# A change to a kernel

A Trainium2 kernel in Tile. Each change is traced through the code before it is run; then its result is given, and at the end why.

## The inputs

From the reference program:

~~~python
kernel_name = 'mk_adj_resnorm_d2_adj_512_b29884'
def setup_inputs(seed: int = 0):
    np.random.seed(seed)
    _w = jnp.asarray
    def _rec_inputs():
        import jax
        import jax.numpy as jnp
        _gk = jax.random.key(seed)
        x = -0.0005207 + 1.001 * jax.random.normal(jax.random.fold_in(_gk, 1), (4096, 512), jnp.float32)
        _a = jax.random.bernoulli(jax.random.fold_in(_gk, 2), 0.0078125, (4096, 4096))
        _af = _a.astype(jnp.float32)
        adj = _af
        return x, adj
    x, adj = _rec_inputs()
    def _L0_gnn_setup():
        import jax, jax.numpy as jnp
        import numpy as np
        N = 4096
        IN = 512
        D = 128
        H = 4
        SLOPE = 0.2
        NEG = -1e+30
        key = jax.random.key(seed)
        ks = jax.random.split(key, 8)
        stdv = 1.0 / np.sqrt(H * D)
        inputs = jax.random.normal(ks[0], (N, IN), jnp.float32)
        adjacency = jax.random.randint(ks[1], (N, N), 0, 2).astype(jnp.float32)
        weight = jax.random.uniform(ks[2], (IN, H * D), jnp.float32, -stdv, stdv)
        weight_u = jax.random.uniform(ks[3], (H, D, 1), jnp.float32, -1.0, 1.0)
        weight_v = jax.random.uniform(ks[4], (H, D, 1), jnp.float32, -1.0, 1.0)
        bias = jax.random.uniform(ks[5], (1, H * D), jnp.float32, -stdv, stdv)
        proj_w = jax.random.normal(ks[6], (IN, H * D), jnp.float32) * 0.02
        proj_b = jnp.zeros((H * D,), jnp.float32)
        return {'inputs': inputs, 'adjacency': adjacency, 'weight': weight, 'weight_u': weight_u, 'weight_v': weight_v, 'bias': bias, 'proj_w': proj_w, 'proj_b': proj_b}
    _L0_gnn_all = _L0_gnn_setup()
    _L0_gnn_in = {k: v for k, v in _L0_gnn_all.items() if k in ('weight', 'weight_u', 'weight_v', 'bias', 'proj_w', 'proj_b', )}
    del _L0_gnn_all
    def _L1_gnn_setup():
        import jax, jax.numpy as jnp
        import numpy as np
        N = 4096
        INPUT_DIM = 512
        KEY_DIM = 64
        OUT_DIM = 512
        N_HEADS = 8
        IDENTITY_BIAS = 0.01
        MASK_VAL = 1e+16
        def _xavier(key, shape, gain=np.sqrt(2.0)):
            std = gain * np.sqrt(2.0 / (shape[-2] + shape[-1]))
            return jax.random.normal(key, shape, dtype=jnp.float32) * np.float32(std)
        key = jax.random.key(seed)
        kx, ka, kk, kq, kv, ko = jax.random.split(key, 6)
        node_matrix = jax.random.normal(kx, (N, INPUT_DIM), dtype=jnp.float32)
        adjacency_matrix = jax.random.bernoulli(ka, 0.01, (N, N)).astype(jnp.float32)
        Wks = _xavier(kk, (N_HEADS, INPUT_DIM, KEY_DIM))
        Wqs = _xavier(kq, (N_HEADS, INPUT_DIM, KEY_DIM))
        Wvs = _xavier(kv, (N_HEADS, INPUT_DIM, KEY_DIM))
        Wo = _xavier(ko, (N_HEADS, KEY_DIM, OUT_DIM))
        return {'node_matrix': node_matrix, 'adjacency_matrix': adjacency_matrix, 'Wks': Wks, 'Wqs': Wqs, 'Wvs': Wvs, 'Wo': Wo}
    _L1_gnn_all = _L1_gnn_setup()
    _L1_gnn_in = {k: v for k, v in _L1_gnn_all.items() if k in ('Wks', 'Wqs', 'Wvs', 'Wo', )}
    del _L1_gnn_all
    return {
        "x": x,
        "adj": adj,
        "L0_gnn_weight": _L0_gnn_in["weight"],
        "L0_gnn_weight_u": _L0_gnn_in["weight_u"],
        "L0_gnn_weight_v": _L0_gnn_in["weight_v"],
        "L0_gnn_bias": _L0_gnn_in["bias"],
        "L0_gnn_proj_w": _L0_gnn_in["proj_w"],
        "L0_gnn_proj_b": _L0_gnn_in["proj_b"],
        "L1_gnn_Wks": _L1_gnn_in["Wks"],
        "L1_gnn_Wqs": _L1_gnn_in["Wqs"],
        "L1_gnn_Wvs": _L1_gnn_in["Wvs"],
        "L1_gnn_Wo": _L1_gnn_in["Wo"],
    }
~~~

## The kernel

This version passes the check below. Parts that the changes do not touch are left out, as marked.

~~~python
from contextlib import ExitStack
import concourse.bass as bass
import concourse.tile as tile
from concourse import mybir
from concourse.masks import make_identity
from concourse._compat import with_exitstack
F32 = mybir.dt.float32
BF16 = mybir.dt.bfloat16
I32 = mybir.dt.int32
F8 = mybir.dt.float8e4
AF = mybir.ActivationFunctionType
ALU = mybir.AluOpType
AX = mybir.AxisListType
DRAM = bass.MemoryType.DRAM
PSUM = bass.MemoryType.PSUM
P = 128
EPS = 1e-5
NEG = -1e30
SLOPE = 0.2
MASK_VAL = 1e16
IDENTITY_BIAS = 0.01
LOWEST = -3.0e38
F_MAX = 40.0
SUM_MIN = 1e-20
SUM_MAX = 1e30
class Later:
    def __init__(self):
        self.n = 0
        self.todo = []
    def at(self, steps, fn):
        self.todo.append((self.n + steps, fn))
    def step(self):
        self.n += 1
        due = [fn for n, fn in self.todo if n <= self.n]
        self.todo = [(n, fn) for n, fn in self.todo if n > self.n]
        for fn in due:
            fn()
    def flush(self):
        while self.todo:
            self.step()
# ... lines 41 to 57 left out
):
    nc = tc.nc
    N, D = x.shape
    H0, D0, _ = weight_u.shape
    H1, _, KD = wks.shape
    NT = N // P
    NG = NT // 4
    KC = D // P
    PW = 1024
    NP = N // PW
    BT = PW // P
    LA = 6
    HP = P // KD
    const = ctx.enter_context(tc.tile_pool(name="gconst", bufs=1))
    small = ctx.enter_context(tc.tile_pool(name="gsmall", bufs=3))
    dram = ctx.enter_context(tc.tile_pool(name="gdram", bufs=1, space=DRAM))
    ident = const.tile([P, P], F32, name="ident")
    make_identity(nc, ident)
    minus_half = const.tile([P, 1], F32, name="minus_half")
    nc.gpsimd.memset(minus_half, -0.5)
    base_d = [dram.tile([P, D], F32, name=f"base_d{i}") for i in range(NT)]
    x1_d = [dram.tile([P, D], F32, name=f"x1_d{i}") for i in range(NT)]
    q_d = [dram.tile([P, KC, 4, P], F32, name=f"q_d{g}") for g in range(NG)]
    def rows(src, g):
        return src[g * 4 * P:(g + 1) * 4 * P, :].rearrange("(t p) d -> p t d", p=P)
    def on_all_partitions(src, n):
        return bass.AP(tensor=src.tensor, offset=src.offset, ap=[[0, P], [1, n]])
    def layernorm(dst, y):
        st = small.tile([P, 6], F32, name="bn_st")
        nc.vector.bn_stats(st, y)
        mv = small.tile([P, 2], F32, name="bn_mv")
        nc.vector.bn_aggr(mv, st)
        ve = small.tile([P, 1], F32, name="bn_ve")
        nc.gpsimd.tensor_scalar(ve, mv[:, 1:2], EPS, None, op0=ALU.add)
        rs = small.tile([P, 1], F32, name="bn_rs")
        nc.gpsimd.tensor_tensor(rs, ve, minus_half, op=ALU.pow)
        nc.vector.tensor_scalar(dst, y, mv[:, 0:1], rs, op0=ALU.subtract, op1=ALU.mult)
    def transpose_group(dst, src, psum, tag):
        for c in range(KC):
            p = psum.tile([P, 4, P], F32, name=tag)
            for t in range(4):
                nc.tensor.transpose(p[:, t, :], src[:, t, c * P:(c + 1) * P], ident)
            if c % 2:
                nc.vector.tensor_copy(dst[:, c, :], p.rearrange("p t r -> p (t r)"))
            else:
                nc.scalar.activation(dst[:, c, :], p.rearrange("p t r -> p (t r)"), AF.Copy)
    def attention(heads, width, values, front, finish, ring, work, psum, copy_engine):
        pending = []
        state = {}
        def drain():
            if pending:
                pending.pop(0)()
        def products(i, h, c, k, pt):
            def go():
                o = state[i]["o"]
                for b in range(4):
                    j = c * BT + k * 4 + b
                    nc.tensor.matmul(o[:, h * width:(h + 1) * width], pt[:, b, :],
                                     values[:, j, h * width:(h + 1) * width],
                                     start=(j == 0), stop=(j == NT - 1))
                if h == heads - 1 and j == NT - 1:
                    s = state.pop(i)
                    finish(i, s["o"], s["nm"], s["sums"])
            return go
        def back(i, h, c):
            s = state[i]
            if h == 0 and c == 0:
                s["o"] = psum.tile([P, heads * width], F32, name="o_ps", bufs=1)
# ... lines 126 to 128 left out
            for k in range(BT // 4):
                p = psum.tile([P, 4, P], F32, name="t_ps", bufs=2)
# ... lines 131 to 133 left out
                pt = work.tile([P, 4, P], F32, name="pt", bufs=3)
# ... lines 135 to 141 left out
        for n in range(len(steps) + LA):
            if n < len(steps):
                i, h, c = steps[n]
                if h == 0 and c == 0:
                    state[i] = {
                        "nm": small.tile([P, heads], F32, name="nm"),
                        "sums": small.tile([P, heads, NP], F32, name="sums"),
                    }
                if c == 0:
                    mx = small.tile([P, NP], F32, name="mx")
                z = ring.tile([P, PW], F32, name="z")
# ... lines 153 to 161 left out
    def one_over_sums(sums, heads):
        total = small.tile([P, heads], F32, name="total")
        nc.vector.tensor_reduce(total, sums, AX.X, ALU.add)
        rinv = small.tile([P, heads], F32, name="rinv")
        nc.vector.reciprocal(rinv, total)
        return rinv
    with tc.tile_pool(name="l0", bufs=1) as l0:
        support = l0.tile([P, NT, D], F32, name="support")
        f1_b = l0.tile([P, H0, N], F32, name="f1_b")
        f2 = l0.tile([P, NT, H0], F32, name="f2")
        with tc.tile_pool(name="l0s", bufs=2) as sp, \
                tc.tile_pool(name="l0sp", bufs=2, space=PSUM) as ps:
            w_sb = sp.tile([P, KC, D], F32, name="w_sb", bufs=1)
            pw_sb = sp.tile([P, KC, D], F32, name="pw_sb", bufs=1)
            uv = sp.tile([P, 2, D], F32, name="uv", bufs=1)
            bb = sp.tile([P, 2, D], F32, name="bb", bufs=1)
            xs = {}
            def load_x(g):
                xs[g] = sp.tile([P, 4, D], F32, name="x_sb")
                nc.sync.dma_start(xs[g], rows(x, g))
# ... lines 182 to 189 left out
            for g in range(NG):
# ... lines 191 to 193 left out
                xT = sp.tile([P, KC, 4 * P], F32, name="xT")
                transpose_group(xT, xg, ps, "t_ps")
                f1 = sp.tile([P, 4, H0], F32, name="f1")
                for t in range(4):
                    i = 4 * g + t
                    s_ps = ps.tile([P, D], F32, name="s_ps")
# ... lines 200 to 202 left out
                    b_ps = ps.tile([P, D], F32, name="b_ps")
# ... lines 204 to 207 left out
                    for k, f in ((0, f1[:, t, :]), (1, f2[:, i, :])):
                        prod = sp.tile([P, H0, D0], F32, name="prod")
# ... lines 210 to 212 left out
                    base = sp.tile([P, D], F32, name="base")
# ... lines 214 to 216 left out
                for h in range(H0):
                    p = ps.tile([P, 4, P], F32, name="f_ps")
# ... lines 219 to 223 left out
        with tc.tile_pool(name="l0w", bufs=2) as wp, \
                tc.tile_pool(name="l0r", bufs=LA + 2) as ring, \
                tc.tile_pool(name="l0p", bufs=1, space=PSUM) as ps:
            adjs = {}
            bases = {}
            def load_adj(i, c):
                adjs[i, c] = wp.tile([P, PW], F32, name="adj_sb", bufs=NP + 1)
                nc.sync.dma_start(adjs[i, c], adj[i * P:(i + 1) * P, c * PW:(c + 1) * PW])
            def front0(i, h, c, z, m):
                if i == 0 and h == 0:
                    load_adj(0, c)
                if h == 1 and c == 0:
                    bases[i] = wp.tile([P, D], F32, name="y0")
# ... lines 237 to 242 left out
                pen = wp.tile([P, PW], F32, name="pen")
# ... lines 244 to 249 left out
            def finish0(i, o, nm, sums):
                rinv = one_over_sums(sums, H0)
                nc.vector.scalar_tensor_tensor(rinv, nm, -NEG, rinv, op0=ALU.not_equal,
                                               op1=ALU.mult)
                agg = wp.tile([P, H0, D0], F32, name="agg", bufs=1)
                nc.vector.tensor_mul(agg, o.rearrange("p (h d) -> p h d", h=H0),
                                     rinv[:, :, None].to_broadcast([P, H0, D0]))
                y = bases.pop(i)
                nc.vector.tensor_add(y, y, agg.rearrange("p h d -> p (h d)"))
                layernorm(y, y)
                nc.sync.dma_start(x1_d[i], y)
            attention(H0, D0, support, front0, finish0, ring, wp, ps, lambda k: "scalar")
    with tc.tile_pool(name="l1", bufs=1) as l1:
        kT = l1.tile([P, KC, N], F32, name="kT")
        v = l1.tile([P, NT, D], F32, name="v")
        wo_sb = l1.tile([P, KC, D], F32, name="wo_sb")
        nc.scalar.dma_start(wo_sb, wo.rearrange("(c a) k e -> (a k) c e", a=HP))
        with tc.tile_pool(name="l1s", bufs=2) as sp, \
                tc.tile_pool(name="l1sp", bufs=2, space=PSUM) as ps:
            w3 = {}
            for name, src in (("wk", wks), ("wv", wvs), ("wq", wqs)):
                w3[name] = sp.tile([P, KC, H1, KD], F32, name=name, bufs=1)
# ... lines 272 to 276 left out
            def load_x1(g):
                x1s[g] = sp.tile([P, 4, D], F32, name="x1_sb")
                for t in range(4):
                    nc.sync.dma_start(x1s[g][:, t, :], x1_d[4 * g + t])
            load_x1(0)
            for g in range(NG):
                if g + 1 < NG:
                    load_x1(g + 1)
                xT = sp.tile([P, KC, 4 * P], F32, name="x1T", bufs=1)
                transpose_group(xT, x1s.pop(g), ps, "t_ps")
                qg = sp.tile([P, KC, 4 * P], F32, name="q_sb", bufs=1)
                for m in range(KC):
                    k_ps = ps.tile([P, 4 * P], F32, name="k_ps")
# ... lines 290 to 293 left out
                    q_ps = ps.tile([P, 4 * P], F32, name="q_ps")
# ... lines 295 to 299 left out
                for t in range(4):
                    v_ps = ps.tile([P, D], F32, name="v_ps")
# ... lines 302 to 305 left out
        with tc.tile_pool(name="l1w", bufs=2) as wp, \
                tc.tile_pool(name="l1r", bufs=LA + 2) as ring, \
                tc.tile_pool(name="l1p", bufs=1, space=PSUM) as ps:
# ... lines 309 to 311 left out
            def load_q(i):
                qs[i] = wp.tile([P, KC, P], F32, name="qT")
                nc.sync.dma_start(qs[i], q_d[i // 4][:, :, i % 4, :])
            def load_pen(i, c):
                a = wp.tile([P, PW], F32, name="pen_sb", bufs=NP + 1)
                nc.sync.dma_start(a, adj[i * P:(i + 1) * P, c * PW:(c + 1) * PW])
                d = i * P - c * PW
                diag = 0 <= d < PW
                if diag:
                    nc.vector.tensor_tensor(a[:, d:d + P], a[:, d:d + P], ident, op=ALU.max)
                nc.gpsimd.tensor_scalar(a, a, -1.0, MASK_VAL, op0=ALU.add, op1=ALU.mult)
                if diag:
                    nc.vector.scalar_tensor_tensor(a[:, d:d + P], ident, IDENTITY_BIAS,
                                                   a[:, d:d + P], op0=ALU.mult, op1=ALU.add)
                pens[i, c] = a
            def front1(i, h, c, z, m):
# ... lines 328 to 331 left out
                if h == 1 and c == 0:
                    x1t[i] = wp.tile([P, D], F32, name="y1")
# ... lines 334 to 337 left out
                s_ps = ps.tile([P, PW], F32, name="s_ps", bufs=2)
# ... lines 339 to 348 left out
            def finish1(i, o, nm, sums):
                rinv = one_over_sums(sums, H1)
                o_sb = wp.tile([P, H1, KD], F32, name="o_sb", bufs=1)
# ... lines 352 to 354 left out
                t_ps = ps.tile([P, KC, P], F32, name="m_ps")
                for c in range(KC):
                    nc.tensor.transpose(t_ps[:, c, :], flat[:, c * P:(c + 1) * P], ident)
                oT = wp.tile([P, KC, P], F32, name="oT", bufs=1)
                nc.vector.tensor_copy(oT, t_ps)
                y_ps = ps.tile([P, D], F32, name="m_ps")
# ... lines 361 to 386 left out
):
    nc = tc.nc
    N, D = x.shape
    H0, D0, _ = weight_u.shape
    H1, _, KD = wks.shape
    NT = N // P
    G = 512
    NG = N // G
    GT = G // P
    KC = D // P
    HP = P // KD
    NP1 = H1 // HP
    CH = 8
    NCH = NT // CH
    W0 = D0 + 1
    W = 1024
    NW = N // W
    WT = W // P
    CJ = 4
    NCJ = NT // CJ
    BK = 3
    MS = 64
    MA = 32
    ctx.enter_context(tc.manual_schedule())
    main = ctx.enter_context(ExitStack())
    const = main.enter_context(tc.tile_pool(name="const", bufs=1))
    small = main.enter_context(tc.tile_pool(name="small", bufs=6))
    dram = main.enter_context(tc.tile_pool(name="dram", bufs=1, space=DRAM))
    ident = const.tile([P, P], F32, name="ident")
    make_identity(nc, ident)
    minus_half = const.tile([P, 1], F32, name="minus_half")
    nc.gpsimd.memset(minus_half, -0.5)
    ones = const.tile([P, KD], F32, name="ones")
    nc.gpsimd.memset(ones, 1.0)
    ident_e = const.tile([P, P], F32, name="ident_e")
    nc.vector.tensor_scalar(ident_e, ident, 1.0100501670841679, None, op0=ALU.mult)
    most = const.tile([P, NG * NP1], F32, name="most")
    total = const.tile([P, NG * NP1], F32, name="total")
    base_d = [dram.tile([P, D], F32, name=f"base_d{i}") for i in range(NT)]
    x1_d = [dram.tile([P, D], F32, name=f"x1_d{i}") for i in range(NT)]
    sup_d = [dram.tile([P, NT, W0], F32, name=f"sup_d{h}") for h in range(H0)]
    fr_d = [dram.tile([2, H0, W], F32, name=f"fr_d{w}") for w in range(NW)]
    adj_d = [[dram.tile([W, CJ * P], BF16, name=f"adj_d{w}_{c}") for c in range(NCJ)]
             for w in range(NW)]
    x1T_d = [dram.tile([P, KC, G], F32, name=f"x1T_d{g}") for g in range(NG)]
    k_d = [[dram.tile([P, 2, G], F32, name=f"k_d{m}_{c}") for c in range(NCH)]
           for m in range(NP1)]
    v_d = [[dram.tile([P, CH, P], F32, name=f"v_d{m}_{c}") for c in range(NCH)]
           for m in range(NP1)]
    q_d = [[dram.tile([P, G], F32, name=f"q_d{m}_{g}") for g in range(NG)]
           for m in range(NP1)]
    def on_all_partitions(src, n):
        return bass.AP(tensor=src.tensor, offset=src.offset, ap=[[0, P], [1, n]])
    def normal_factors(y):
        st = small.tile([P, 6], F32, name="bn_st")
        nc.vector.bn_stats(st, y)
        mv = small.tile([P, 2], F32, name="bn_mv")
        nc.vector.bn_aggr(mv, st)
        ve = small.tile([P, 1], F32, name="bn_ve")
        nc.gpsimd.tensor_scalar(ve, mv[:, 1:2], EPS, None, op0=ALU.add)
        rs = small.tile([P, 1], F32, name="bn_rs")
        nc.gpsimd.tensor_tensor(rs, ve, minus_half, op=ALU.pow)
        nb = small.tile([P, 1], F32, name="bn_nb")
# ... lines 450 to 452 left out
    def wait_by_tile(name, bufs, **kw):
        return tc.tile_pool(name=name, bufs=bufs, reuse_waits="tile", **kw)
    span = const.tile([P, NG, 4], F32, name="span")
    right = main.enter_context(ExitStack())
    xp = right.enter_context(tc.tile_pool(name="xp", bufs=2, space=PSUM, side="right"))
    later = Later()
    with tc.tile_pool(name="l0", bufs=NG) as l0, \
            tc.tile_pool(name="l0t", bufs=NCJ) as adjT_p, \
            tc.tile_pool(name="l0w", bufs=2) as wp, \
            tc.tile_pool(name="op", bufs=6, space=PSUM) as op:
        LA = 3
# ... lines 464 to 468 left out
        def narrow(w, c):
            if w:
                token = small.tile([P, 1], F32, name="token")
                nc.vector.memset(token, 0.0)
                seen = small.tile([P, 1], F32, name="seen")
                nc.gpsimd.tensor_copy(seen, token)
            nc.gpsimd.dma_start(adj_d[w][c],
                                adj[w * W:(w + 1) * W, c * CJ * P:(c + 1) * CJ * P])
        def turn_in0(w, c):
            stage[w, c] = adjT_p.tile([P, CJ, W], BF16, name="stage", bufs=2)
            nc.sync.dma_start_transpose(stage[w, c], adj_d[w][c])
        def shrink(w, c, k):
            if k == 0:
                adjT[w, c] = pools[w % 2][0].tile([P, CJ, W], F8, name="adjT", bufs=NCJ)
            nc.scalar.activation(adjT[w, c][:, k, :], stage[w, c][:, k, :], AF.Copy,
                                 saturate=False)
        def values(n, g):
            sup[n, g] = pools[n % 2][1].tile([P, GT, W0], F32, name="sup_t", bufs=NG)
            return sup[n, g]
        def load_fr(w, h):
            fr_t[w, h] = wp.tile([P, 2, W], F32, name="fr_t")
            src = fr_d[w]
            nc.sync.dma_start(
                fr_t[w, h],
                bass.AP(tensor=src.tensor, offset=src.offset + h * W,
                        ap=[[0, P], [H0 * W, 2], [1, W]]))
        def front(w, h, j):
            fr = fr_t[w, h]
            if j % 2 == 0:
                z = wp.tile([P, 2, W], F8, name="z")
# ... lines 499 to 502 left out
                az = wp.tile([P, 2, W], F8, name="az")
# ... lines 504 to 507 left out
            p = wp.tile([P, W], F32, name="p", bufs=LA + 1)
# ... lines 509 to 512 left out
        with tc.tile_pool(name="l0s", bufs=2) as sp:
            w_sb = [sp.tile([P, D], F32, name=f"w_sb{c}", bufs=1) for c in range(KC)]
            pw_sb = [sp.tile([P, D], F32, name=f"pw_sb{c}", bufs=1) for c in range(KC)]
            uv = sp.tile([P, 2, D], F32, name="uv", bufs=1)
            bb = sp.tile([P, 2, D], F32, name="bb", bufs=1)
            xs = {}
            def load_x(g):
                for t in range(GT):
                    i = g * GT + t
                    xs[i] = sp.tile([P, D], F32, name="x_sb", bufs=3 * GT)
                    nc.sync.dma_start(xs[i], x[i * P:(i + 1) * P, :])
# ... lines 524 to 533 left out
            def factors(g, s4):
                t0, t1 = g * GT, (g + 1) * GT
                a = sp.tile([P, GT, H0], F32, name="aj")
                nc.scalar.activation(a, fs[g][:, 0], AF.Exp)
                dj[g] = l0.tile([P, GT, H0], F32, name="dj")
                nc.scalar.activation(dj[g], fs[g][:, 0], AF.Exp, scale=SLOPE - 1.0)
                fr = sp.tile([P, 2, H0, GT], F32, name="fr")
# ... lines 541 to 555 left out
                def rest():
                    p = op.tile([P, G], F32, name="o_ps")[0:2 * H0 * GT, 0:P]
                    nc.tensor.transpose(p, fr.rearrange("p k h t -> p (k h t)"), ident)
                    row = sp.tile([2 * H0 * GT, P], F32, name="fr_row")
                    nc.vector.tensor_copy(row, p)
                    r0 = g * G % W
                    nc.sync.dma_start(
                        fr_d[g * G // W][:, :, r0:r0 + G].rearrange(
                            "k h (t r) -> (k h) t r", r=P), row)
# ... lines 565 to 572 left out
            beside.setdefault(NT - 2, []).append(lambda: [front(*u) for u in steps[0:LA]])
            xTs = {}
            def turn_x(g, c):
                if c == 0:
                    xTs[g] = sp.tile([P, KC, G], F32, name="xT")
                p = xp.tile([P, GT, P], F32, name="x_ps")
                for t in range(GT):
                    nc.tensor.transpose(p[:, t, :], xs[g * GT + t][:, c * P:(c + 1) * P], ident)
                dst = xTs[g][:, c, :]
                if c % 2:
                    nc.vector.tensor_copy(dst, p.rearrange("p t r -> p (t r)"))
                else:
                    nc.scalar.activation(dst, p.rearrange("p t r -> p (t r)"), AF.Copy)
            for c in range(KC):
                turn_x(0, c)
            for g in range(NG):
                xg = [xs[g * GT + t] for t in range(GT)]
                xT = xTs.pop(g)
                if g == 0:
                    nc.gpsimd.tensor_add(bb[:, 0, :], bb[:, 0, :], bb[:, 1, :])
                for t in range(GT):
                    nc.gpsimd.tensor_tensor(xg[t], xg[t], bb[:, 0, :], op=ALU.add)
                fs[g] = l0.tile([P, 2, GT, H0], F32, name="f")
                s4 = sp.tile([P, GT, H0, W0], F32, name="s4")
                for t in range(GT):
                    i = g * GT + t
                    if t == 1 and g + 2 < NG:
                        load_x(g + 2)
                    for fn in beside.get(i, []):
                        fn()
                    s_ps = op.tile([P, G], F32, name="o_ps")
                    for c in range(KC):
                        nc.tensor.matmul(s_ps, xT[:, c, t * P:(t + 1) * P], w_sb[c],
                                         start=(c == 0), stop=(c == KC - 1))
                    if g + 1 < NG:
                        turn_x(g + 1, t)
                    b_ps = op.tile([P, G], F32, name="o_ps")
                    for c in range(KC):
                        nc.tensor.matmul(b_ps, xT[:, c, t * P:(t + 1) * P], pw_sb[c],
                                         start=(c == 0), stop=(c == KC - 1))
                    nc.scalar.activation(s4[:, t, :, 0:D0],
                                         s_ps.rearrange("p (h d) -> p h d", h=H0), AF.Copy)
                    for k in range(2):
                        prod = sp.tile([P, H0, D0], F32, name="prod")
# ... lines 617 to 620 left out
                    base = sp.tile([P, D], F32, name="base", bufs=4)
                    nc.vector.tensor_tensor(base, b_ps, xg[t], op=ALU.add)
                    nc.sync.dma_start(base_d[i], base)
                    later.step()
                factors(g, s4)
            later.flush()
        turn_p = right.enter_context(wait_by_tile("turn", 2, side="right"))
        wk = turn_p.tile([P, KC, H1, KD], F32, name="wk", bufs=1)
        xTs = {}
        def load_w(dst, src, c):
            nc.sync.dma_start(dst[:, c], src[:, c * P:(c + 1) * P, :].rearrange("h p k -> p h k"))
        def load_xT(g):
            xTs[g] = turn_p.tile([P, KC, G], F32, name="xT1")
            nc.sync.dma_start(xTs[g], x1T_d[g])
        with wait_by_tile("l0v", 2) as vp:
            pools[1] = vp, vp
            def beside_unit(w, h, j):
                n = w * H0 + h
                if j == 2 * LA and n + 1 < len(passes):
                    w1, h1 = passes[n + 1]
                    load_fr(w1, h1)
                    for g in range(NG):
                        nc.sync.dma_start(values(n + 1, g), sup_d[h1][:, g * GT:(g + 1) * GT, :])
                u = h * NT + j
                if w + 1 < NW:
                    for c in range(NCJ):
                        if u == 20 + 10 * c:
# ... lines 648 to 650 left out
                        for k in range(CJ):
                            if u == 58 + 9 * c + 4 * k // 3:
                                shrink(w + 1, c, k)
                elif u % 4 == 0 and NT <= u < NT + 4 * KC:
                    load_w(wk, wks, (u - NT) // 4)
                elif h == H0 - 1 and j in (NT // 2, NT // 2 + CJ):
                    load_xT((j - NT // 2) // CJ)
            def finish(w, h, o):
                if h == 0:
                    agg_t[w] = turn_p.tile([P, WT, H0, D0], F32, name="agg", bufs=1)
                rinv = {}
                def invert(k):
                    width = min(BK, WT - k * BK)
                    den = small.tile([P, BK], F32, name="den")
                    nc.vector.tensor_scalar(den[:, 0:width], o[k][:, 0:width, D0], 1e-30, None,
                                            op0=ALU.max)
                    rinv[k] = small.tile([P, BK], F32, name="rinv")
                    nc.vector.reciprocal(rinv[k][:, 0:width], den[:, 0:width])
                def divide(t):
                    k, b = t // BK, t % BK
                    nc.scalar.activation(agg_t[w][:, t, h, :], o[k][:, b, 0:D0], AF.Copy,
                                         scale=rinv[k][:, b:b + 1])
                for k in range(len(o)):
                    later.at(2, lambda k=k: invert(k))
                for t in range(WT):
                    later.at(4 + t, lambda t=t: divide(t))
                    if h == H0 - 1:
                        later.at(5 + t, lambda t=t: add_base(w, t))
                        later.at(12 + 3 * t // 2, lambda t=t: close(w, t))
            def add_base(w, t):
                nc.gpsimd.dma_start(agg_t[w][:, t].rearrange("p h d -> p (h d)"),
                                    base_d[w * WT + t], accum_op=ALU.add)
            def close(w, t):
                i = w * WT + t
                y = agg_t[w][:, t].rearrange("p h d -> p (h d)")
                rs, nb = normal_factors(y)
                def normalise():
                    nc.scalar.activation(y, y, AF.Identity, bias=nb, scale=rs)
                    nc.sync.dma_start(x1_d[i], y)
                later.at(6, normalise)
                later.at(8 if w + 1 < NW else 11, lambda: turn(y, i))
            def turn(y, i):
                p = xp.tile([P, KC, P], F32, name="x_ps")
                for c in range(KC):
                    nc.tensor.transpose(p[:, c, :], y[:, c * P:(c + 1) * P], ident)
                later.at(2, lambda: turned(p, i))
            def turned(p, i):
                x1T = turn_p.tile([P, KC, P], F32, name="x1T", bufs=4)
                nc.scalar.activation(x1T, p, AF.Copy)
                nc.sync.dma_start(x1T_d[i // GT][:, :, i % GT * P:(i % GT + 1) * P], x1T)
            for n, (w, h, j) in enumerate(steps):
# ... lines 702 to 704 left out
                if j == 0:
                    o_t[w, h] = [op.tile([P, G], F32, name="o_ps")[:, 0:BK * W0].rearrange(
# ... lines 707 to 714 left out
                if j == NT - 1:
                    finish(w, h, o_t.pop((w, h)))
                later.step()
            for _ in range(4 + WT):
                later.step()
    with wait_by_tile("l1", 1) as l1, wait_by_tile("l1a", 2) as lp, \
            wait_by_tile("l1p", 3, space=PSUM) as ps:
        wo_sb = l1.tile([P, KC, D], F32, name="wo_sb")
        nc.scalar.dma_start(wo_sb, wo.rearrange("(c a) k e -> (a k) c e", a=HP))
        kt, vt, qt, at, mdt, pt, q_sum, o_t, o_sb, a_sum, on_t = ({} for _ in range(11))
        def turn_in(dst, g, j0):
            r = g * G % W
            nc.sync.dma_start_transpose(dst, adj_d[g * G // W][j0 // CJ][r:r + G, :])
        def load_adjT(g, c):
            at[g, c] = lp.tile([P, CH, G], BF16, name="adjT1", bufs=NCH + 2)
            for n in range(0, CH, CJ):
                turn_in(at[g, c][:, n:n + CJ, :], g, c * CH + n)
        def load_md(g):
            mdb = lp.tile([P, GT, G], BF16, name="mdb", bufs=1)
            turn_in(mdb, g, g * GT)
            mdt[g] = lp.tile([P, GT, G], F32, name="md")
            nc.gpsimd.dma_start(mdt[g], mdb)
        def finish_md(g):
            for t in range(GT):
                d = mdt[g][:, t, t * P:(t + 1) * P]
                nc.vector.tensor_tensor(d, d, ident_e, op=ALU.max)
        def load_kv(g, m, c):
            kt[g, m, c] = lp.tile([P, 2 * G], F32, name="k_sb", bufs=3)
            nc.sync.dma_start(kt[g, m, c], k_d[m][c].rearrange("p a r -> p (a r)"))
            vt[g, m, c] = lp.tile([P, CH, P], F32, name="v_sb", bufs=3)
            nc.sync.dma_start(vt[g, m, c], v_d[m][c])
        def load_q(g, m):
            qt[g, m] = lp.tile([P, G], F32, name="q_sb")
            nc.sync.dma_start(qt[g, m], q_d[m][g])
        with wait_by_tile("l1s", 2) as sp:
            wq = sp.tile([P, KC, H1, KD], F32, name="wq", bufs=1)
            wv = sp.tile([P, KC, H1, KD], F32, name="wv", bufs=1)
# ... lines 752 to 755 left out
            def keys_or_queries(g, w, dst):
                for m in range(0, NP1, 2):
                    s = ps.tile([P, HP, G], F32, name="s_ps")
                    for n in range(2):
                        for c in range(KC):
                            nc.tensor.matmul(s[:, n, :], w[:, c, (m + n) * P:(m + n + 1) * P],
                                             xTs[g][:, c, :], start=(c == 0), stop=(c == KC - 1))
                    kq = sp.tile([P, HP, G], F32, name="kq")
                    if w is wk:
                        nc.vector.tensor_copy(kq, s)
                    else:
                        nc.scalar.activation(kq, s, AF.Copy, scale=float(KD) ** -0.5)
                    for n in range(2):
                        nc.sync.dma_start(dst[m + n][g // 2][:, g % 2, :] if w is wk
                                          else dst[m + n][g], kq[:, n, :])
                    later.step()
                    later.step()
            def all_values(g):
                vg = sp.tile([P, GT, D], F32, name="vg")
                for t in range(0, GT, 2):
                    v2 = ps.tile([P, HP, G], F32, name="s_ps")
                    for n in range(2):
                        for c in range(KC):
                            nc.tensor.matmul(v2[:, n, :],
                                             xTs[g][:, c, (t + n) * P:(t + n + 1) * P],
                                             wv[:, c, :], start=(c == 0), stop=(c == KC - 1))
                    nc.scalar.activation(vg[:, t, :], v2[:, 0, :], AF.Copy)
                    nc.vector.tensor_copy(vg[:, t + 1, :], v2[:, 1, :])
                    later.step()
                    later.step()
                for m in range(NP1):
                    nc.sync.dma_start(v_d[m][g // 2][:, g % 2 * GT:(g % 2 + 1) * GT, :],
                                      vg[:, :, m * P:(m + 1) * P])
            keys_or_queries(0, wk, k_d)
            keys_or_queries(1, wk, k_d)
            for g in range(NG):
                if g and g + 1 < NG:
                    load_xT(g + 1)
                if g == NG - 3:
                    load_md(0)
                    load_adjT(0, 0)
                    load_q(0, 0)
                    load_kv(0, 0, 0)
                if g == NG - 2:
                    for c in range(1, NCH):
                        load_adjT(0, c)
                if g == NG - 1:
                    finish_md(0)
                if g > 1:
                    keys_or_queries(g, wk, k_d)
                keys_or_queries(g, wq, q_d)
                all_values(g)
                xTs.pop(g)
            later.flush()
        right.close()
        with wait_by_tile("l1w", 2) as wp, wait_by_tile("l1o", 1, space=PSUM) as op:
            NB = 3
            later = Later()
            pairs = [(g, m) for g in range(NG) for m in range(NP1)]
            units = [(g, m, j) for g, m in pairs for j in range(NT)]
            index = {u: n for n, u in enumerate(units)}
            def loads(u):
                n = index[u]
                g, m, j = u
                if j % CH == 0:
                    if n + CH < len(units):
                        g1, m1, j1 = units[n + CH]
                        if j1 == 0:
                            load_q(g1, m1)
                        load_kv(g1, m1, j1 // CH)
                    if m == NP1 - 1 and g + 1 < NG:
                        load_adjT(g + 1, j // CH)
                if m == 1 and j == 0 and g + 1 < NG:
                    load_md(g + 1)
                if m == 2 and j == 0 and g + 1 < NG:
                    finish_md(g + 1)
            def scores(g, m, j):
                loads((g, m, j))
                s = ps.tile([P, HP, G], F32, name="s_ps")
                a = j % CH * P
                k = kt[g, m, j // CH]
                for c in range(0, P, MS):
                    for e in range(HP):
                        r = slice(e * KD, (e + 1) * KD)
                        nc.tensor.matmul(s[c:c + MS, e, :], k[r, a + c:a + c + MS],
                                         qt[g, m][r, :], start=True, stop=True)
                return s
            def both_heads(j):
                return j % 2 == 0 and j % 16 != 14
            def weigh(g, m, j, s):
                nc.scalar.activation(s, s, AF.Exp)
                p = wp.tile([P, HP, G], F32, name="p1", bufs=10)
                if j // GT == g:
                    mask = mdt[g][:, j % GT, None, :]
                else:
                    mask = at[g, j // CH][:, j % CH, None, :]
                nc.vector.tensor_tensor(p, s, mask.to_broadcast([P, HP, G]), op=ALU.mult)
                pt[g, m, j] = p
            def add_up(g, m, j):
                if j < 2:
                    return
                p = pt[g, m, j]
                if j == 2:
                    q_sum[g, m] = wp.tile([P, HP, G], F32, name="q_sum")
                    q = q_sum[g, m]
                    nc.gpsimd.tensor_tensor(q, pt[g, m, 0], p, op=ALU.add)
                    nc.gpsimd.tensor_tensor(q[:, 1, :], q[:, 1, :], pt[g, m, 1][:, 1, :],
                                            op=ALU.add)
                    return
                q = q_sum[g, m]
                if both_heads(j):
                    nc.gpsimd.tensor_tensor(q, q, p, op=ALU.add)
                    return
                nc.gpsimd.tensor_tensor(q[:, 1, :], q[:, 1, :], p[:, 1, :], op=ALU.add)
                if j == 3:
                    a_sum[g, m] = op.tile([P, G], F32, name="a_ps")
                    nc.vector.tensor_tensor(a_sum[g, m], pt[g, m, 1][:, 0, :], p[:, 0, :],
                                            op=ALU.add)
                else:
                    a = a_sum[g, m]
                    nc.vector.tensor_tensor(a, a, p[:, 0, :], op=ALU.add)
                if j == NT - 1:
                    part = wp.tile([P, G], F32, name="a_sb")
# ... lines 879 to 881 left out
            def products(g, m, j):
                if j == 0:
                    o_t[g, m] = op.tile([P, G], F32, name="o1_ps")
                o = o_t[g, m]
                p = pt[g, m, j]
                v = vt[g, m, j // CH]
                for c in range(0, P, MA):
                    r = slice(c, c + MA)
                    nc.tensor.matmul(o[r, :], v[:, j % CH, r], p[:, c // KD, :],
                                     start=(j == 0), stop=(j == NT - 1))
            def all_sums(g, m, s):
                q = q_sum.pop((g, m))
                for c in range(0, P, MA):
                    nc.tensor.matmul(s[c:c + MA, :], ones[:, 0:MA], q[:, c // KD, :],
                                     start=True, stop=True)
            def divide(g, m, s):
                if m == 0:
                    on_t[g] = wp.tile([P, NP1, G], F32, name="on")
                n = index[g, m, 0] // NT
                den = wp.tile([P, G], F32, name="den1")
                nc.scalar.activation(den, s, AF.Copy, accum_out=total[:, n:n + 1])
                r = wp.tile([P, G], F32, name="r1")
                def invert(t):
                    a = slice(t * P, (t + 1) * P)
                    nc.vector.reciprocal(r[:, a], den[:, a])
                def rest():
                    nc.scalar.activation(den, r, AF.Copy, accum_out=most[:, n:n + 1])
                    nc.gpsimd.tensor_tensor(on_t[g][:, m, :], o_sb.pop((g, m)), r, op=ALU.mult)
                for t in range(GT):
                    later.at(1 + t, lambda t=t: invert(t))
                later.at(GT + 2, rest)
            def divide_at_once(g, m, s):
                n = index[g, m, 0] // NT
                r = wp.tile([P, G], F32, name="r1")
                o = o_sb.pop((g, m))
                for t in range(GT):
                    a = slice(t * P, (t + 1) * P)
                    nc.vector.reciprocal(r[:, a], s[:, a])
                    nc.vector.tensor_tensor(on_t[g][:, m, a], o[:, a], r[:, a], op=ALU.mult)
                for src, sums in ((s, total), (r, most)):
                    den = wp.tile([P, G], F32, name="den1")
                    nc.scalar.activation(den, src, AF.Copy, accum_out=sums[:, n:n + 1])
            def project(g, t, s, ms=range(NP1)):
                for m in ms:
                    nc.tensor.matmul(s, on_t[g][:, m, t * P:(t + 1) * P], wo_sb[:, m, :],
                                     start=(m == 0), stop=(m == NP1 - 1))
            def close1(g, t, s):
                i = g * GT + t
                y = wp.tile([P, D], F32, name="y1", bufs=4)
                nc.sync.dma_start(y, x1_d[i])
                nc.vector.tensor_tensor(y, y, s, op=ALU.add)
                rs, nb = normal_factors(y)
                def normalise():
                    nc.scalar.activation(y, y, AF.Identity, bias=nb, scale=rs)
                    nc.sync.dma_start(out[i * P:(i + 1) * P, :], y)
                later.at(6, normalise)
# ... lines 938 to 940 left out
            last_pair = [list(range(a, b)) for a, b in zip(ends, ends[1:])]
            tiles = [(g, t) for g in range(NG) for t in range(GT)]
            last = []
            def step(batch, extra_sum, extra_tile):
                got = [scores(*u) for u in batch]
                if extra_sum or extra_tile:
                    extra = ps.tile([P, HP, G], F32, name="s_ps")
                if extra_sum:
                    all_sums(*extra_sum, extra[:, 0, :])
                if extra_tile:
                    project(*extra_tile, extra[:, 1, :])
                for u, su in zip(batch, got):
                    weigh(*u, su)
                if extra_tile:
                    close1(*extra_tile, extra[:, 1, :])
                if extra_sum:
                    divide(*extra_sum, extra[:, 0, :])
                for u in batch:
                    add_up(*u)
                for g, m, j in last:
                    products(g, m, j)
                for g, m, j in last:
                    if j == NT - 1:
                        o_sb[g, m] = wp.tile([P, G], F32, name="o_sb")
                        nc.scalar.activation(o_sb[g, m], o_t.pop((g, m)), AF.Copy)
                last[:] = batch
                later.step()
            for n, (g, m) in enumerate(pairs):
                for js in per_pair if n + 1 < len(pairs) else last_pair:
                    whole = len(js) == NB
                    step([(g, m, j) for j in js],
                         None if whole or n < 1 else pairs[n - 1],
                         None if whole or n < NP1 + 1 else tiles[n - NP1 - 1])
            step([], None, None)
            step([], None, tiles[-5])
            for _ in range(4):
                later.step()
            den_ps = ps.tile([P, HP, G], F32, name="s_ps")[:, 0, :]
            all_sums(*pairs[-1], den_ps)
            y_ps = [op.tile([P, G], F32, name=name) for name in ("o1_ps", "a_ps")]
            for n in range(2):
                project(*tiles[n - 4], y_ps[n], range(NP1 - 1))
            divide_at_once(*pairs[-1], den_ps)
            for n in range(2):
                project(*tiles[n - 4], y_ps[n], [NP1 - 1])
                close1(*tiles[n - 4], y_ps[n])
                later.step()
            for t in tiles[-2:]:
                step([], None, t)
            later.flush()
    with tc.tile_pool(name="fin", bufs=1) as fin, \
            tc.tile_pool(name="finp", bufs=1, space=PSUM) as ps:
        ok = fin.tile([P, 8], F32, name="ok")
        ends = fin.tile([P, 6], F32, name="ends")
# ... lines 995 to 999 left out
        for n, (value, limit, op) in enumerate((
                (ends[:, 2:3], F_MAX, ALU.is_le), (ends[:, 3:4], F_MAX, ALU.is_le),
                (ends[:, 4:5], -F_MAX, ALU.is_ge), (ends[:, 5:6], -F_MAX, ALU.is_ge),
                (ends[:, 0:1], SUM_MAX, ALU.is_le), (ends[:, 1:2], 1.0 / SUM_MIN, ALU.is_le))):
            nc.vector.tensor_scalar(ok[:, n:n + 1], value, limit, None, op0=op)
        all_ok = fin.tile([P, 1], F32, name="all_ok")
        nc.vector.tensor_reduce(all_ok, ok[:, 0:6], AX.X, ALU.min)
        count = ps.tile([1, 1], F32, name="count")
        nc.tensor.matmul(count, all_ok, ones[:, 0:1], start=True, stop=True)
        count_i = fin.tile([1, 1], I32, name="count_i")
        nc.vector.tensor_copy(count_i, count)
# ... lines 1011 to 1015 left out
_INS = ['x', 'adj', 'L0_gnn_weight', 'L0_gnn_weight_u', 'L0_gnn_weight_v', 'L0_gnn_bias',
        'L0_gnn_proj_w', 'L0_gnn_proj_b', 'L1_gnn_Wks', 'L1_gnn_Wqs', 'L1_gnn_Wvs', 'L1_gnn_Wo']
_OUTS = [((4096, 512), 'float32')]
def kernel(**inputs):
# ... lines 1020 to 1026 left out
    for name in _INS:
        a = _np.ascontiguousarray(inputs[name])
        arrays[f"in_{name}_dram"] = a
        args.append(nc.dram_tensor(f"in_{name}_dram", a.shape, _mybir.dt.from_np(a.dtype), kind="ExternalInput").ap())
    for i, (shape, dtype) in enumerate(_OUTS):
        dt = _mybir.dt.from_np(_np.dtype(dtype))
        args.append(nc.dram_tensor(f"out_{i}_dram", shape, dt, kind="ExternalOutput").ap())
# ... lines 1034 to 1039 left out
~~~

## The check

Each version is built for the chip and then run in the instruction-level simulator with its race detector on. The run must end, and the outputs must be finite and agree with the reference within bounds. A version can fail by a data race, a semaphore race, a deadlock, NaN or inf, wrong values, a read of memory that it has not written, or a refusal by the build. The simulator fills memory that was never written with NaN and refuses most reads of bytes that still belong to an earlier tile. Tile gives a tile its slot at its first write; tiles of one tag take their slots in the order in which the code first writes them, while other ready work may be reordered; a deadlock over slots is found when the kernel is built.

## Change 1, to the kernel above

~~~diff
--- before.py
+++ after.py
@@ -604,12 +604,14 @@
                     for c in range(KC):
                         nc.tensor.matmul(s_ps, xT[:, c, t * P:(t + 1) * P], w_sb[c],
                                          start=(c == 0), stop=(c == KC - 1))
-                    if g + 1 < NG:
+                    if g + 1 < NG and t == GT - 1:
                         turn_x(g + 1, t)
                     b_ps = op.tile([P, G], F32, name="o_ps")
                     for c in range(KC):
                         nc.tensor.matmul(b_ps, xT[:, c, t * P:(t + 1) * P], pw_sb[c],
                                          start=(c == 0), stop=(c == KC - 1))
+                    if g + 1 < NG and t < GT - 1:
+                        turn_x(g + 1, t)
                     nc.scalar.activation(s4[:, t, :, 0:D0],
                                          s_ps.rearrange("p (h d) -> p h d", h=H0), AF.Copy)
                     for k in range(2):
@@ -644,7 +646,7 @@
                 u = h * NT + j
                 if w + 1 < NW:
                     for c in range(NCJ):
-                        if u == 20 + 10 * c:
+                        if u == 16 + 8 * c:
                             narrow(w + 1, c)
                         if u == 44 + 9 * c:
                             turn_in0(w + 1, c)
@@ -746,6 +748,17 @@
         def load_q(g, m):
             qt[g, m] = lp.tile([P, G], F32, name="q_sb")
             nc.sync.dma_start(qt[g, m], q_d[m][g])
+        def score(g, m, j):
+            s = ps.tile([P, HP, G], F32, name="s_ps")
+            a = j % CH * P
+            k = kt[g, m, j // CH]
+            for c in range(0, P, MS):
+                for e in range(HP):
+                    r = slice(e * KD, (e + 1) * KD)
+                    nc.tensor.matmul(s[c:c + MS, e, :], k[r, a + c:a + c + MS],
+                                     qt[g, m][r, :], start=True, stop=True)
+            return s
+        first = {}
         with wait_by_tile("l1s", 2) as sp:
             wq = sp.tile([P, KC, H1, KD], F32, name="wq", bufs=1)
             wv = sp.tile([P, KC, H1, KD], F32, name="wv", bufs=1)
@@ -773,14 +786,25 @@
             def all_values(g):
                 vg = sp.tile([P, GT, D], F32, name="vg")
                 for t in range(0, GT, 2):
-                    v2 = ps.tile([P, HP, G], F32, name="s_ps")
+                    at_end = g == NG - 1 and t == GT - 2
+                    if at_end:
+                        for n in range(3):
+                            first[n] = score(0, 0, n)
+                            nc.scalar.activation(first[n], first[n], AF.Exp)
+                        v2 = [xp.tile([P, GT, P], F32, name="x_ps").rearrange("p t r -> p (t r)")
+                              for _ in range(2)]
+                    else:
+                        v2 = ps.tile([P, HP, G], F32, name="s_ps")
+                        v2 = [v2[:, n, :] for n in range(2)]
                     for n in range(2):
                         for c in range(KC):
-                            nc.tensor.matmul(v2[:, n, :],
-                                             xTs[g][:, c, (t + n) * P:(t + n + 1) * P],
+                            nc.tensor.matmul(v2[n], xTs[g][:, c, (t + n) * P:(t + n + 1) * P],
                                              wv[:, c, :], start=(c == 0), stop=(c == KC - 1))
-                    nc.scalar.activation(vg[:, t, :], v2[:, 0, :], AF.Copy)
-                    nc.vector.tensor_copy(vg[:, t + 1, :], v2[:, 1, :])
+                    nc.scalar.activation(vg[:, t, :], v2[0], AF.Copy)
+                    if at_end:
+                        nc.scalar.activation(vg[:, t + 1, :], v2[1], AF.Copy)
+                    else:
+                        nc.vector.tensor_copy(vg[:, t + 1, :], v2[1])
                     later.step()
                     later.step()
                 for m in range(NP1):
@@ -831,19 +855,12 @@
                     finish_md(g + 1)
             def scores(g, m, j):
                 loads((g, m, j))
-                s = ps.tile([P, HP, G], F32, name="s_ps")
-                a = j % CH * P
-                k = kt[g, m, j // CH]
-                for c in range(0, P, MS):
-                    for e in range(HP):
-                        r = slice(e * KD, (e + 1) * KD)
-                        nc.tensor.matmul(s[c:c + MS, e, :], k[r, a + c:a + c + MS],
-                                         qt[g, m][r, :], start=True, stop=True)
-                return s
+                return first[index[g, m, j]] if index[g, m, j] in first else score(g, m, j)
             def both_heads(j):
                 return j % 2 == 0 and j % 16 != 14
             def weigh(g, m, j, s):
-                nc.scalar.activation(s, s, AF.Exp)
+                if index[g, m, j] not in first:
+                    nc.scalar.activation(s, s, AF.Exp)
                 p = wp.tile([P, HP, G], F32, name="p1", bufs=10)
                 if j // GT == g:
                     mask = mdt[g][:, j % GT, None, :]
@@ -972,9 +989,9 @@
                          None if whole or n < 1 else pairs[n - 1],
                          None if whole or n < NP1 + 1 else tiles[n - NP1 - 1])
             step([], None, None)
+            for _ in range(3):
+                later.step()
             step([], None, tiles[-5])
-            for _ in range(4):
-                later.step()
             den_ps = ps.tile([P, HP, G], F32, name="s_ps")[:, 0, :]
             all_sums(*pairs[-1], den_ps)
             y_ps = [op.tile([P, G], F32, name=name) for name in ("o1_ps", "a_ps")]
~~~

### Trace

1. The hunks in order.
- a. `turn_x(g + 1, t)` moves behind the `b_ps` matmuls for `t < 3`. It touches tags `x_ps` (pool `xp`, 2 slots), `xT` (2 slots) and `x_sb`.
- b. `narrow(w + 1, c)` fires at `u == 16 + 8 * c`. It touches DRAM `adj_d[w+1][c]` and tags `token`, `seen`.
- c. New helper `score` on tag `s_ps` (pool `l1p`, 3 slots of `[128, 2, 512]` fp32), and a dict `first`.
- d. At `g == 7, t == 2` `all_values` makes three scores with Exp, takes `v2` from two `x_ps` tiles and evacuates both on ScalarE.
- e. `scores` returns `first[...]` for units 0 to 2, and `weigh` skips Exp for them.
- f. Tail: four `later.step()` after `step([], None, tiles[-5])` become three before it.

2. Hunk a. Does the later `turn_x` read an `xs` tile that `xg[t] += bb` has already changed? That add touches `xs[g*4+t]` at the head of iteration g. All four `turn_x(g+1, ·)` calls still lie inside iteration g, before the add of g+1. `xTs[g+1]` is still allocated at `c == 0`, and `xTs.pop(g+1)` comes after chunk 3. Each `x_ps` tile is written and copied out inside `turn_x`, so no slot is held longer.

3. Hunk b. With `NCJ = 8`, the new triggers are u = 16, 24, …, 72, and `turn_in0` fires at 44, 53, …, 107. For c = 0 the order is 16 before 44, for c = 4 it is 48 before 80, and for c = 7 it is 72 before 107. `adj_d[w][c]` is a distinct tile per (w, c), written once, and its writer is traced before its reader. All triggers are under 128.

4. Hunks c and d, inputs of the early scores. `score(0, 0, n)` reads `kt[0, 0, 0]` columns `n*128` to `n*128+127` of 1024, and `qt[0, 0]`. Both are loaded at `g == NG - 3 = 5` from `k_d[0][0]` (halves written by `keys_or_queries(0/1, wk, k_d)`) and `q_d[0][0]` (written at g = 0). All bytes exist by g = 7. The matmul body equals the removed one.

5. Slots of `s_ps`. At g = 7 the order is two key tiles, two query tiles, `v2` for t = 0, then `first[0..2]`. Each earlier tile's readers (`kq` copies, `vg` copies) are traced before the first tiles, so each slot frees. The three first tiles then hold all three slots until `weigh`. Does anything before `weigh` need a fourth? The t = 2 values use `x_ps`, and g = 7 is the last group. The `later` queue holds only layer-0 items, which use `x_ps` and SBUF. In the first `step`, n = 0 gives `extra_sum` and `extra_tile` both None. `range(3)` equals `NB = 3`, so a whole first batch takes units 0 to 2 from `first`. The printed lines do not settle the batch sizes, since `per_pair` is left out.

6. Slots of `x_ps` in d. Two tiles are live at once and `xp` has `bufs=2`. Each is 4·128·4 = 2048 bytes, one bank. Is a layer-0 `turn` tile still pending? The last `finish` queues `close(t=7)` at 12+10 = 22, `turn` 11 later and `turned` 2 later, so 35 steps. One step in the loop and 12 after it make 13. Two key calls add 8, giving 21, and g = 0 and g = 1 add 8 each, giving 37. All are done long before g = 7. `right.close()` comes after both copies. PSUM stays at 6 + 2 = 8 banks. Each matmul group has `start=(c == 0)` in its own bank, and ScalarE may read PSUM.

7. Hunk e. `index` numbers (0, 0, j) as j, so `first` keys 0, 1, 2 match. `loads` still runs first. Exp is applied exactly once per tile, and VectorE's multiply reads the tile after ScalarE's in-place write of that same tile.

8. Hunk f, the queue by hand. `whole = len(js) == NB` gates the extras, so the non-whole batch of pair n = 31 carries `extra_sum = pairs[30]` and `extra_tile = tiles[26]`. Its position in `last_pair` is left out (lines 938 to 940). With 32 = 10·3 + 2, call the counter T during that step.
- `divide(7, 2)` queues inverts at T+1..T+4 and `rest` at T+6.
- `close1(tiles[26])` queues `normalise` at T+6.

9. Does `rest` of pair 30 run before its product is read? `rest` writes `on_t[7][:, 2, :]`. The reader is `project(*tiles[n - 4], y_ps[n], range(NP1 - 1))`, with m = 0, 1, 2 on `on_t[7]`. Take the worst case, with the short batch last. Old count: its own step T+1, `step([])` T+2, `step(tiles[-5])` T+3, four more T+7. New count: T+1, T+2, three more T+5, `step(tiles[-5])` T+6. `Later.step` runs `n <= self.n`, so `rest` at T+6 is traced at the end of that step, before `all_sums` and `project`. The margin is zero but it holds. An earlier short batch only adds steps.

10. Other queued items in the tail. `add_up` at `j == NT - 1` may queue the fold of `a_sb` into `q_sum`, in lines 879 to 881, which are left out. That step's counter is T in the worst case. The tail now gives 6 steps before `all_sums(*pairs[-1])` instead of 7. The printed lines show no delay to test against this.

11. `tiles[-5]` is (6, 3). It reads `on_t[6]`, whose m = 3 part came from `divide` of pair 27 during pair 28, so it is long complete. `on` has 2 slots, for g = 6 and 7.

12. Tags in `divide_at_once`. `r1` and `den1` (2 slots) of pair 30 are last read in `rest`, which is traced first. `o_sb.pop((7, 3))` was filled in `step([], None, None)`, which also frees `o1_ps` for `y_ps[0]`.

13. Delayed `normalise` and slot cycles. `close1(tiles[27])` now runs at counter T+5, so its `normalise` falls at T+11. The counter then goes T+6 after that step, T+7 and T+8 for tiles 28 and 29, T+9 for tile 30. `y1` has 4 slots.
- Tile 26 is released at T+6.
- Tiles 27, 28, 29, 30 fill four slots, tile 30 taking 26's slot.
- Tile 31 is allocated at counter T+9 and needs the slot of tile 27, whose `normalise` is traced only at T+11, in `later.flush()`.
- In the old order tile 27 closed at T+2 and normalised at T+8+1 = T+8 due, reached at the step after tile 28, before tile 31 (counter T+10).

14. Follow that. Five `y1` tiles (27 to 31) are live in trace order against 4 slots, independent of T. Tile 31's first write is `nc.sync.dma_start(y, x1_d[i])` on the sync queue, and it must wait for tile 27's release. That release needs `nc.sync.dma_start(out[...], y)` of tile 27, on the same sync queue and traced later. The kernel runs under `tc.manual_schedule()`, and the queue-spacing with `Later` throughout rests on trace order being issue order. In that order the load waits on a store queued behind it, which is a cycle. If the store could be hoisted, the cycle would break, since ScalarE's `normalise` of 27 does not depend on tile 31. Recount: tile 27 closes at X, due X+6. Steps reach X+1, X+2, X+3, X+4, and tile 31 closes at X+4, which is less than X+6. In the old order tile 31 closed at X+8.

15. Weighing. Hunks a to e close on their lines, and step 9 holds with no margin. The fault lies in steps 13 and 14: five live `y1` tiles on four slots, with the freeing store behind the waiting load on one queue. The forecast is a deadlock over slots found at build. A pass remains possible only if ready work is reordered despite the manual schedule.

Verdict before the run: it deadlocks (chance of passing: 14 in 100).

### Result

The version deadlocked.

~~~text
DeadlockException: Deadlock detected!
Tile y1_26144 (needed by I-26145, InstDMACopy from kernel.py::948) is waiting for a slot of tag 'y1' (without tag= or offset=, a tile's tag is its name) of pool 'l1w' (bufs=4); all of that tag's slots are held by y1_26050, y1_26091, y1_26106, y1_26125.
If the tiles on a line above must be live at the same time, raise bufs= for their tag or give some of them another tag.
  line 1051, in kernel: with _tile.TileContext(nc) as tc:
~~~

## Trying a fix

Steps 13 and 14 found this fault: y1_26144 is tile 31's `y`, and the four holders are tiles 27 to 30 in `l1w` with `bufs=4`. The moved steps left tile 27's `normalise` due at X+6 but tile 31 closing at X+4, so two counts are missing.

~~~diff
--- before.py
+++ after.py
@@ -1003,4 +1003,6 @@
                 close1(*tiles[n - 4], y_ps[n])
                 later.step()
+            for _ in range(2):
+                later.step()
             for t in tiles[-2:]:
                 step([], None, t)
~~~

Tile 30 now closes at X+5, and that step reaches X+6 and traces tile 27's store. Tile 31 then closes at X+6 with tiles 28 to 30 holding three slots. No tile or space is added, and the six `small` slots cover the live factors. The late projection of tile 27 stays. The remaining risk is the zero margin of `rest` and the left-out fold, or a race hidden in the early scores; both look sound. Chance of passing: 86 in 100.

The patched version passed the check.

The run confirms that the two added steps free the slot and that no second fault stops the check; it shows nothing of a chip, where the patched version was not run. The patch cures the fault and keeps every hunk, but tile 31's load now follows tile 27's store. `bufs=5` for `y1`, or a shorter delay in `later.at(6, normalise)`, would be other places.

The forecast's "zero margin of `rest`" is false: four steps lie between `rest` and its reader. Its remark on the fold guessed at left-out lines.

## Why change 1 failed

The rule comes from the message and the code: a `y1` slot frees only after the tile's last access, the store in `normalise`, which is traced six steps after `close1`. A fifth tile may be written only once the first one's store is traced. Before the change the four `later.step()` calls after tile 27's close put tile 31 at X+8, past X+6.

On a chip. The build stops while the instructions are being ordered, so no program exists and nothing reaches a chip.

The trace in hindsight. Steps 13 and 14 decided it.

Step 13: "T+8+1 = T+8" is false; T+2 plus 6 gives T+8.

Step 15: "holds with no margin" is false. The left-out line that sets `ends` makes `last_pair`'s short batch units 18 and 19, and four batches follow, so `rest` runs at T+6 and `project` follows at T+10. For the same reason step 13's counters for tiles 27 to 31 are four too low: tile 27 closes at T+9, not T+5. The distances between those tiles are unchanged. Step 12 is false for `den1`: its last read is in `invert`, and `rest` writes it; the slot still frees after `rest`.

Steps 5, 8, 9 and 10 rested on left-out lines. `per_pair` confirms a first batch of units 0 to 2. The patched version leaves the six steps before `all_sums(*pairs[-1], den_ps)` as the change set them and passes in the simulator, which closes step 10's doubt there. The message shows that no holder of a `y1` slot was released ahead of the waiting load.

To carry over. When `later.step()` calls are moved or removed around tiles whose last access is deferred by `later.at(n, ...)`, count the tiles of that tag first written before the deferred access is traced, and compare the count with the tag's `bufs`.
